# A change to a kernel

A Trainium2 kernel in raw Bass. Each change is traced through the code before it is run; then its result is given, and at the end why.

## The inputs

From the reference program:

~~~python
kernel_name = 'mk_flamingo_gated_d2_seqx_r8_b286d2'
~~~

The reference program's inputs, by name, type and shape:

~~~text
x: float32 [4, 256, 128]
ctx_512: float32 [4, 512, 64]
g_xattn: float32 [2]
g_ffn: float32 [2]
L0_xattn_Wk: float32 [128, 128]
L0_xattn_bk: float32 [128]
L0_xattn_Wq: float32 [128, 128]
L0_xattn_bq: float32 [128]
L0_xattn_Wv: float32 [128, 128]
L0_xattn_bv: float32 [128]
L0_xattn_Wck: float32 [64, 128]
L0_xattn_bck: float32 [128]
L0_xattn_Wcq: float32 [128, 128]
L0_xattn_bcq: float32 [128]
L0_xattn_Wcv: float32 [64, 128]
L0_xattn_bcv: float32 [128]
L0_xattn_Wp: float32 [128, 128]
L0_xattn_bp: float32 [128]
L0_ffn_gate_w: float32 [8, 128]
L0_ffn_wi_gate: float32 [8, 512, 128]
L0_ffn_wi_up: float32 [8, 512, 128]
L0_ffn_wo: float32 [8, 128, 512]
L1_xattn_Wq: float32 [128, 128]
L1_xattn_bq: float32 [128]
L1_xattn_Wk: float32 [64, 128]
L1_xattn_bk: float32 [128]
L1_xattn_Wv: float32 [64, 128]
L1_xattn_bv: float32 [128]
L1_ffn_Wg: float32 [8, 128]
L1_ffn_bg: float32 [8]
L1_ffn_w1: float32 [8, 256, 128]
L1_ffn_w2: float32 [8, 128, 128]
~~~

## The kernel

This version passes the check below. Parts that the changes do not touch are left out, as marked.

~~~python
from contextlib import ExitStack
import concourse.bass as bass
from concourse import mybir
F32 = mybir.dt.float32
BF16 = mybir.dt.bfloat16
U32 = mybir.dt.uint32
ALU = mybir.AluOpType
ACT = mybir.ActivationFunctionType
AX = mybir.AxisListType
P = 128
BANK = 512
EPS = 1e-5
CAPACITY_FACTOR = 1.25
# ... lines 14 to 17 left out
def flamingo_gated_kernel(nc, a, out):
    B, S, D = a["x"].shape
    SC, DC = a["ctx_512"].shape[1:]
    H = 16
    HD = D // H
    SCALE = float(HD) ** -0.5
    NT = B * S // P
    QT = S // P
    NC = B * SC // P
    CT = SC // P
    TOK = B * S
    E = a["L0_ffn_gate_w"].shape[0]
    NF0 = a["L0_ffn_wi_gate"].shape[1] // P
    NF1 = a["L1_ffn_w1"].shape[1] // 2 // P
    CAPACITY = max(int(TOK / E * CAPACITY_FACTOR), 1)
    assert D == P and QT == 2 and CT == 4 and NF1 == 1 and NF0 == 4 and E == 8 and HD == 8
    PAIR, PAR = H // 2, 2
    NPROD = len(Q_PART)
    GROUP = 64 // HD
    M_ROW = NPROD
    QW = 2 * S
    KW = S + SC
    XW = QW + KW
    HA = HD + 1
    QUAD = 4
# ... lines 43 to 47 left out
    with ctx:
        def sb(name, shape, dt=F32):
            return ctx.enter_context(nc.sbuf_tensor(name, shape, dt))
        def sem(name):
            return ctx.enter_context(nc.semaphore(name))
# ... lines 53 to 57 left out
        w_p = sb("w_p", [P, D])
# ... lines 59 to 66 left out
        b1_row = sb("b1_row", [1, D])
        b_col = sb("b_col", [P, 3])
        b1_col = sb("b1_col", [P, 1])
        b_v = sb("b_v", [DC + 1, D])
        b_p = sb("b_p", [P, D])
        b_g = sb("b_g", [P, E])
        gates = sb("gates", [P, 4])
        tanh_g = sb("tanh_g", [P, 4])
        gw_rows = sb("gw_rows", [E, 2, D])
        gw_t = sb("gw_t", [P, 2, E])
        ident = sb("ident", [P, P])
        ident_b = sb("ident_b", [P, P], BF16)
        mask_b = sb("mask_b", [P, P], BF16)
        upto_b = sb("upto_b", [P, P], BF16)
        ones_b = sb("ones_b", [P, KW], BF16)
        iota_e = sb("iota_e", [P, E])
# ... lines 83 to 88 left out
        h_rows = sb("h_rows", [P, NT, D + 1])
        h_sb = h_rows[:, :, 0:D]
        h_t = sb("h_t", [P, TOK])
# ... lines 92 to 116 left out
        y_sb, y_t = h_sb, h_t
        x1_sb = sb("x1_sb", [P, NT, D])
        c_sb = x1_sb[:, :, :].rearrange("p t (u d) -> p (t u) d", d=DC)
        lg = sb("lg", [P, NT, E])
        top = sb("top", [P, NT, 8])
        top_i = sb("top_i", [P, NT, 8], U32)
        top_f = sb("top_f", [P, 2, NT])
        gap = sb("gap", [P, NT])
        e_gap = sb("e_gap", [P, NT])
        w_top = sb("w_top", [P, 2, NT])
        pick = sb("pick", [P, 2, NT, E])
        pick_b = sb("pick_b", [P, 2, NT, E], BF16)
# ... lines 129 to 137 left out
        SLOTS = 2 * CAPACITY
# ... lines 139 to 141 left out
        ZROWS = E * SLOTS
        rows_in = nc.dram_tensor("rows_in", [ZROWS, D + 1], F32, kind="Internal").ap()
        rows_back = nc.dram_tensor("rows_back", [2 * TOK, D], F32, kind="Internal").ap()
        slot_base = sb("slot_base", [P, 2, NT])
        cnt = sb("cnt", [P, 2, NT])
        chosen = sb("chosen", [P, 2, NT, E])
        valid = sb("valid", [P, 2, NT])
        slot = sb("slot", [P, 2, NT])
        put_f = sb("put_f", [P, 2, NT])
        put_at = sb("put_at", [P, 2, NT], U32)
# ... lines 152 to 171 left out
        psum = ctx.enter_context(nc.psum_tensor("psum", [P, 8 * BANK], F32))
        def bank(i, n=1):
            return psum[:, i * BANK:(i + n) * BANK]
# ... lines 175 to 179 left out
        in_late = sem("in_late")
# ... lines 181 to 187 left out
        h_in = [sem(f"h_in{i}") for i in range(4)]
# ... lines 189 to 198 left out
        s1_free = sem("s1_free")
# ... lines 200 to 205 left out
        ot_in = sem("ot_in")
        o_full = sem("o_full")
        o_clear = sem("o_clear")
        rec_in = sem("rec_in")
# ... lines 210 to 217 stand in the diff
        x1_in = sem("x1_in")
        x3_in = sem("x3_in")
        x4_in = sem("x4_in")
        ht_full = [sem(f"ht_full{i}") for i in range(4)]
        ht_act = [sem(f"ht_act{i}") for i in range(4)]
        ht_dve = [sem(f"ht_dve{i}") for i in range(4)]
        lg_full = [sem(f"lg_full{i}") for i in range(2)]
        gap_in = [sem(f"gap_in{i}") for i in range(2)]
        e_gap_in = [sem(f"e_gap_in{i}") for i in range(2)]
        pick_in = sem("pick_in")
        zeroed = sem("zeroed")
        put_in = sem("put_in")
        back_in = sem("back_in")
        put_out = sem("put_out")
# ... lines 232 to 236 left out
        count_full = sem("count_full")
# ... lines 238 to 260 left out
        def linker(eng, s):
            count = [0]
            def link(ins):
                count[0] += 1
                ins.then_inc(s, 1)
                eng.wait_ge(s, count[0])
# ... lines 267 to 284 left out
        PP = PAIR // 2
        def units_of(part):
            first = PP * (part % 2)
# ... lines 288 to 292 left out
        pass1 = []
# ... lines 294 to 299 left out
        turn_at = {u[1]: i for i, u in enumerate(pass1) if u[0] == "turn"}
        split_after = {b: max(i for i, u in enumerate(pass1) if u[0] != "turn" and u[1] == b)
                       for b in range(NPART)}
        LEAD = N1 + 7
        def pass1_before(step):
            return min(len(pass1), LEAD + -(-step * (N1 + 1) // (3 * PP)))
        NHEAD = B * H
        def q_cols(kind):
            return kind * S
        def k_cols(kind):
# ... lines 310 to 317 stand in the diff
                    a["L0_ffn_wo"][e].rearrange("d (n f) -> d n f", f=P)]
        block = ctx.enter_context(nc.Block())
        O_BANK = 7
        TAKE_AT = 0
        N_ZERO = 2
        FAR = 1.0e6
# ... lines 324 to 326 left out
        N_IN_LATE = 11
        N_IN_WCK, N_IN_WQ, N_IN_W = 2, 6, 6
        UNITS1 = [(s, e) for s in range(NHT) for e in range(E)]
        CHOOSE_AFTER, WEIGH_AFTER = 2, 3
        HALF_AFTER = 1
# ... lines 332 to 338 stand in the diff
            for r in range(NPROD):
                yield every(qcat, b, r), parts[:, b, Q_PART[r], 0:QW]
        def lay_out_k(b, first, end):
            for r in range(NPROD):
                yield every(kcat, b, r)[:, :, first:end], parts[:, b, K_PART[r], QW + first:QW + end]
# ... lines 344 to 348 left out
        NG = NHEAD // QUAD
        STEPS = 3 * QUAD // 2
        TURN_AT = 1
        ROUNDS_AT = ((), (0, 1), (2,), (3,), (4,), (5,))
        s2_place, ot_place = {}, {}
        for step in range(STEPS * (NG + 1)):
# ... lines 355 to 365 left out
        def _(sp):
            x_in, c_in = a["x"].rearrange("b (t p) d -> p (b t) d", p=P), a["ctx_512"].rearrange("b (t p) d -> p (b t) d", p=P)
            sp.dma_start(x_sb[:, 0:QT, :], x_in[:, 0:QT, :]).then_inc(in_x[0], 16)
# ... lines 369 to 371 left out
            sp.dma_start(x_sb[:, QT:NT, :], x_in[:, QT:NT, :]).then_inc(in_x[1], 16)
            sp.dma_start(c_sb[:, CT:NC, :], c_in[:, CT:NC, :]).then_inc(in_ctx[1], 16)
            def pad(b):
                for r in (M_ROW, M_ROW + 1):
                    sp.dma_start(every(kcat, b, r), ones_b[:, :]).then_inc(pad_in[b], 16)
# ... lines 377 to 393 left out
            count = [0]
# ... lines 395 to 415 left out
            for n in range(NPART):
                sp.wait_ge(s1_free, turn_at[n] + 1)
                for par in range(PAR):
                    r = 3 * PP * 2 * par
                    first = 64 * par + M_ROW
# ... lines 421 to 440 left out
            for e in range(E):
                first = e * SLOTS
# ... lines 443 to 447 left out
            for e in range(E):
# ... lines 449 to 454 left out
                if e == E - 1:
# ... lines 456 to 458 left out
                    for s in range(NHT):
                        half = slice(s * TPH, (s + 1) * TPH)
# ... lines 461 to 468 left out
        def _(pool):
# ... lines 470 to 481 left out
            def rstd_group(i, first, end):
                tiles = slice(first, end)
                pool.wait_ge(stats_in[i], end)
                link(pool.tensor_scalar(ln_rstd[:, tiles], ln_mv[:, tiles, 1], EPS, None, ALU.add))
                pool.tensor_tensor(ln_rstd[:, tiles], ln_rstd[:, tiles], half_neg[:, tiles],
                                   ALU.pow).then_inc(rstd_in[i], 1)
            def rstd(i):
                for first, end in groups_of(i):
                    rstd_group(i, first, end)
# ... lines 491 to 515 left out
            for b in range(SPLIT_DVE, B):
# ... lines 517 to 519 left out
                pool.tensor_tensor(qk_r[:, b % 2, :], qk[:, b % 2, :], parts[:, b, 0, :],
                                   ALU.subtract).then_inc(rest_in, 1)
                pool.wait_ge(mid_in, b - SPLIT_DVE + 1)
                pool.tensor_tensor(parts[:, b, 2, :], qk_r[:, b % 2, :], parts[:, b, 1, :],
                                   ALU.subtract).then_inc(parts_in, 1)
            def normalise(n):
                pool.wait_ge(rec_in, n + 1)
                link(pool.tensor_tensor(o_n[:, n % 2].rearrange("p k h d -> p (k h) d"),
                                        o_sb[:, n % 2].rearrange("p k h d -> p (k h) d")[:, :, 0:HD],
                                        o_rec[:, n % 2].rearrange("p k h -> p (k h)").unsqueeze(2)
                                        .to_broadcast([P, 2 * QT * QUAD, HD]), ALU.mult))
                b, at = n // (H // QUAD), n % (H // QUAD) * QUAD * HD
                pool.tensor_tensor(y_sb[:, QT * b:QT * (b + 1), at:at + QUAD * HD],
                                   o_n[:, n % 2, 0:QT].rearrange("p t h d -> p t (h d)"),
                                   o_n[:, n % 2, QT:2 * QT].rearrange("p t h d -> p t (h d)"),
                                   ALU.add).then_inc(y_in, 1)
            def add_bias():
                pool.wait_ge(in_late, 16 * N_IN_LATE)
                pool.wait_ge(tanh_in, 1)
                link(pool.tensor_scalar(bp_g[:, :], b_p[:, :], tanh_g[:, 0:1], None, ALU.mult))
                pool.tensor_tensor(x1_sb[:, :, :], x_sb[:, :, :], bp_g[:, :].unsqueeze(1).to_broadcast([P, NT, D]),
                                   ALU.add).then_inc(xb_in, 1)
            for head in range(NHEAD):
                if head == 5 * QUAD:
                    add_bias()
                pool.wait_ge(p_in, s2_place[unit_of(head, 0)] + 1)
# ... lines 546 to 565 stand in the diff
                for t in range(NST):
                    m = ST_ROWS[t]
                    pool.indirect_dma_start(out=rows_back[:, :],
                                            out_offset=bass.IndirectOffsetOnAxis(ap=back_at[0:m, e, t:t + 1], axis=0),
                                            in_=eo[0:m, e % 2, t, :], in_offset=None, bounds_check=2 * TOK - 1,
                                            oob_is_err=False).then_inc(eo_out[e % 2], 16)
            rstd(2)
            rstd(3)
        @block.scalar
        def _(act):
            link = linker(act, act_step)
            count = [0]
            def load(dst, src):
                act.dma_start(dst, src).then_inc(in_w, 16)
                count[0] += 1
            act.dma_start(w_ck[0:DC, :], a["L0_xattn_Wck"]).then_inc(in_wck, 16)
            act.dma_start(w_ck[DC:DC + 1, :], a["L0_xattn_bck"].unsqueeze(0)).then_inc(in_wck, 16)
            for c, name in ((B_Q, "bq"), (B_CQ, "bcq"), (B_K, "bk")):
                act.dma_start(b_rows[c:c + 1, :], a["L0_xattn_" + name].unsqueeze(0)).then_inc(in_wq, 16)
            act.wait_ge(consts, 2)
            act.activation(table[:, :], half_neg[:, 0:1], ACT.Exp)
            def split_middle(b):
                act.wait_ge(rest_in, b + 1)
                act.activation(parts[:, b, 1, :], qk_r[:, b % 2, :], ACT.Copy).then_inc(mid_in, 1)
            for j, (kind, i) in enumerate(jobs):
# ... lines 591 to 605 left out
                src, dst = bank(job_bank[j]), qk[:, i % 2, :]
                if kind == "ct":
                    act.activation(c_t[0:DC, i * BANK:(i + 1) * BANK], src[0:DC, :], ACT.Copy).then_inc(job_act, 1)
# ... lines 609 to 620 left out
                elif kind == "v":
                    act.activation(v_aug[:, QT * i:QT * (i + 1), :, 0:HD],
                                   src[:, 0:QT * D].rearrange("p (t h d) -> p t h d", t=QT, h=H),
                                   ACT.Copy).then_inc(job_act, 1)
                elif kind == "cv":
                    act.activation(v_aug[:, NT + CT * i:NT + CT * (i + 1), :, 0:HD],
                                   src.rearrange("p (t h d) -> p t h d", t=CT, h=H), ACT.Copy).then_inc(job_act, 1)
                else:
                    act.activation(dst[:, QW + S:XW], src[:, :], ACT.Copy).then_inc(job_act, 1)
                    if i >= SPLIT_DVE:
                        act.wait_ge(job_act, taken_count(j))
                        act.activation(parts[:, i, 0, :], dst, ACT.Copy).then_inc(high_act, 1)
            act.wait_ge(in_w, 16 * N_IN_W)
            act.activation(tanh_g[:, :], gates[:, :], ACT.Tanh).then_inc(tanh_in, 1)
            def take_values(n):
# ... lines 636 to 638 left out
                act.activation(ot_sb[:, :], bank(O_BANK), ACT.Copy).then_inc(ot_in, 1)
# ... lines 640 to 645 left out
            def take_sums(n):
                act.wait_ge(o_full, n + 1)
                if n >= 2:
                    act.wait_ge(y_in, n - 1)
                act.activation(o_sb[:, n % 2], s2_bank(ot_place[n]).rearrange("p (k h c) -> p k h c", k=2 * QT, h=QUAD)
                               [:, :, :, 0:HA], ACT.Copy).then_inc(p_in, 1)
            for u in range(3 * NHEAD):
                head, w = 2 * (u // 6) + u % 2, (S + P if u % 6 < 2 else BANK)
# ... lines 654 to 656 left out
                if u >= NPT and u % (3 * QUAD) == 0:
                    act.wait_ge(pv_done, u // (3 * QUAD) - 1)
                act.activation(p_slots[u % NPT][:, 0:w], s2_bank(s2_place[u])[:, 0:w], ACT.Exp,
                               scale=SCALE).then_inc(p_in, 1)
                n, k = u // (3 * QUAD), u % (3 * QUAD)
                if k == TAKE_AT and n >= 2:
                    take_values(n - 2)
                if k == 2 * TURN_AT + 1 and n >= 2:
                    take_sums(n - 2)
            take_values(NG - 2)
# ... lines 667 to 679 stand in the diff
                act.wait_ge(tr_full[0], k + 1)
                if e >= 2:
                    act.wait_ge(dn_full[0], e - 1)
                act.activation(w_t[:, e % 2, j, :], bank(k % 2), ACT.Copy).then_inc(wt_in[0], 1)
            def routed_experts():
                def take_down(e):
# ... lines 686 to 688 left out
                    act.activation(eo[:, e % 2, 0:2], bank(6)[:, 0:2 * D].rearrange("p (t d) -> p t d", t=2), ACT.Copy)
                    act.activation(eo[0:ST_ROWS[2], e % 2, 2], bank(6)[0:ST_ROWS[2], 2 * D:3 * D],
                                   ACT.Copy).then_inc(dn_taken[0], 1)
# ... lines 692 to 704 left out
            def dense_experts():
                take_ht(3)
                act.activation(table[:, :], half_neg[:, 0:1], ACT.Silu)
                for i in range(len(UNITS1)):
                    act.wait_ge(gu_full[1], i + 1)
                    if i >= 2:
                        act.wait_ge(hh_in[1], i - 1)
# ... lines 712 to 721 stand in the diff
                if j < B:
                    act.activation(k1_t[:, j * BANK:(j + 1) * BANK], src, ACT.Copy).then_inc(kv1_act, 1)
# ... lines 724 to 729 stand in the diff
                act.wait_ge(tr_full[1], e + 1)
                act.activation(w1_t[:, e], bank(e % 2)[:, 0:3 * P].rearrange("p (m f) -> p m f", m=3),
                               ACT.Copy).then_inc(wt_in[1], 1)
            take_ht(2)
            for s in range(NHT):
                act.wait_ge(q1_full, s + 1)
                act.activation(q1_t[:, s, :], bank(4 + s), ACT.Identity,
                               bias=b1_col[:, :]).then_inc(q1_act, 1)
# ... lines 738 to 745 left out
        def _(dve):
# ... lines 747 to 753 left out
            def statistics(i, s, x):
                tiles = range(*groups_of(i)[s])
                for t in tiles:
                    ins = dve.bn_stats(ln_stats[:, t, :], x[:, t, :])
                link(ins)
                for t in tiles:
                    dve.bn_aggr(ln_mv[:, t, :], ln_stats[:, t, :]).then_inc(stats_in[i], 1)
            def normalise(i, s, x):
                dve.wait_ge(rstd_in[i], s + 1)
                for t in range(*groups_of(i)[s]):
                    dve.tensor_scalar(h_sb[:, t, :], x[:, t, :], ln_mv[:, t, 0:1], ln_rstd[:, t:t + 1],
                                      ALU.subtract, ALU.mult).then_inc(h_in[i], 1)
# ... lines 766 to 800 left out
            def split_max(n):
                dve.wait_ge(s1_free, split_after[n] + 1)
# ... lines 803 to 805 left out
                link(dve.tensor_tensor(nmax_r[:, :, :], whole, part[0], ALU.subtract))
                link(dve.tensor_copy(part[1], nmax_r[:, :, :]))
                dve.tensor_tensor(part[2], nmax_r[:, :, :], part[1], ALU.subtract).then_inc(split_in, 1)
            def divide(n):
                dve.wait_ge(p_in, ot_place[n] + 1)
                dve.reciprocal(o_rec[:, n % 2].rearrange("p k h -> p (k h)"),
# ... lines 812 to 819 stand in the diff
                if u[0] == "turn":
                    if u[1] >= 2:
                        dve.wait_ge(mrow_in[u[1] - 2], 16 * PAR)
                    dve.tensor_copy(nmax_t[:, u[1] % 2, :],
                                    src[0:2 * PAR * 3 * PP, 0:S // 2].bitcast(BF16)).then_inc(s1_free, 1)
                else:
# ... lines 826 to 829 left out
                    dve.tensor_reduce(dst[:, :, n * g:n * (g + 1)],
                                      src.rearrange("p (r q k) -> p r q k", r=PAR, q=n),
                                      AX.X, ALU.max, negate=True).then_inc(s1_free, 1)
                    if i == split_after[b]:
                        split_max(b)
                if i == 1:
                    wait_taken(dve, max(j for j in range(len(jobs)) if job_bank[j] == O_BANK))
# ... lines 837 to 877 stand in the diff
                link(dve.reciprocal(w_top[:, 0, :], w_top[:, 1, :]))
                link(dve.tensor_tensor(w_top[:, 1, :], w_top[:, 0, :], e_gap[:, :], ALU.mult))
            def combine():
                link(dve.tensor_tensor(pick[:, :, :, :].rearrange("p k t e -> p (k t) e"),
                                       pick[:, :, :, :].rearrange("p k t e -> p (k t) e"),
                                       w_top[:, :, :].rearrange("p k t -> p (k t)").unsqueeze(2)
                                       .to_broadcast([P, 2 * NT, E]), ALU.mult))
# ... lines 885 to 905 stand in the diff
            def ways_back():
                for e in range(E):
                    dve.wait_ge(xs_in[e], 16 * 2)
                for rows, tiles in ((slice(0, P), slice(0, 2)), (slice(0, ST_ROWS[2]), slice(2, NST))):
                    number = xs[rows, :, tiles, D]
                    f, n = back_f[rows, :, tiles], tiles.stop - tiles.start
                    link(dve.tensor_scalar(f, number, 0.0, FAR, ALU.is_equal, ALU.mult))
                    link(dve.tensor_tensor(f, f, number, ALU.add))
                    link(dve.tensor_tensor(f, f, rank_off[rows, tiles].unsqueeze(1)
                                           .to_broadcast([rows.stop, E, n]), ALU.add))
                    dve.tensor_copy(back_at[rows, :, tiles], f).then_inc(back_in, 1)
            def routed_experts():
                def take_rows(e):
                    dve.wait_ge(xt_full, e + 1)
                    dve.tensor_copy(xs_t[:, e % 2, :], bank(7)[:, 0:SLOTS]).then_inc(xt_in, 1)
                take_rows(0)
                for e in range(E):
                    for f in range(NF0):
# ... lines 924 to 927 left out
                        dve.tensor_tensor(hh[:, e % 2, f, 0:SLOTS], bank(3 + 2 * (i % 2))[:, 0:SLOTS],
                                          sg[:, i % 2, 0:SLOTS], ALU.mult).then_inc(hh_in[0], 1)
# ... lines 930 to 946 left out
            def dense_experts():
                def take_down(n):
# ... lines 949 to 952 left out
                    for t in range(TPH):
                        src, dst = bank(DN_BANK[n % 4])[:, t * P:(t + 1) * P], acc[:, s * TPH + t, :]
# ... lines 955 to 961 left out
                    if e == E - 1:
                        dve.wait_ge(dn_taken[1], n + 1)
                        half = slice(s * TPH, (s + 1) * TPH)
                        whole = "p t d -> p (t d)"
                        dve.scalar_tensor_tensor(out=x_sb[:, half, :].rearrange(whole),
                                                 in0=acc[:, half, :].rearrange(whole), scalar=tanh_g[:, 3:4],
                                                 in1=x1_sb[:, half, :].rearrange(whole),
                                                 op0=ALU.mult, op1=ALU.add).then_inc(x4_in, 1)
                for i in range(len(UNITS1)):
# ... lines 971 to 973 left out
                    dve.tensor_tensor(hh[:, i % 2, 0, :], bank(3 + 2 * (i % 2)), sg[:, i % 2, :],
                                      ALU.mult).then_inc(hh_in[1], 1)
                    if i == HALF_AFTER - 1:
                        normalise(3, 1, x1_sb)
                    if i == HALF_AFTER:
                        take_ht(3)
                    if i == CHOOSE_AFTER:
                        choose(1)
                    if i == WEIGH_AFTER:
                        weigh(1)
                        combine()
# ... lines 985 to 998 stand in the diff
            take_ht(2)
            def max1(t):
                dve.wait_ge(sc1_full, t + 1)
                dve.tensor_reduce(s1_nmax[:, t:t + 1], bank(t % 2), AX.X, ALU.max, negate=True).then_inc(nm1_in, 1)
            def add_values(t):
                dve.wait_ge(o1_full, t + 1)
                dve.scalar_tensor_tensor(out=x1_sb[:, t, :], in0=bank(4 + t % 2)[:, 0:D], scalar=s1_rec[:, t:t + 1],
                                         in1=x_sb[:, t, :], op0=ALU.mult, op1=ALU.add).then_inc(x3_in, 1)
                if t % TPH == TPH - 1:
# ... lines 1008 to 1026 left out
        def _(pe):
            pe.wait_ge(consts, 1)
            def project(j):
# ... lines 1030 to 1034 left out
                if kind == "xt":
                    for t in range(QT * i, QT * i + QT):
                        pe.wait_ge(h_in[0], t + 1)
# ... lines 1038 to 1060 left out
                elif kind == "v":
                    if i == 0:
                        pe.wait_ge(in_w, 16 * N_IN_W)
                    for t in range(QT):
                        tok = (QT * i + t) * P
# ... lines 1066 to 1069 left out
                else:
                    for t in range(CT):
                        tok = (CT * i + t) * P
# ... lines 1073 to 1077 left out
            def pass1_unit(i):
# ... lines 1079 to 1081 left out
                first = 2 * (i % 2)
                if u[0] == "turn":
                    pe.wait_ge(split_in, u[1] + 1)
                    for t in range(QT):
                        dst = bank(first)[0:2 * PAR * 3 * PP, t * P // 2:(t + 1) * P // 2].bitcast(BF16)
                        src = nmax_p[:, u[1] % 2, PAR * t:PAR * t + PAR].rearrange("p r c q -> p (r c q)")
# ... lines 1088 to 1104 left out
                for n in range(heads):
                    for par in range(PAR):
                        half = slice(64 * par, 64 * par + 64)
# ... lines 1108 to 1111 left out
                        elif kind == "late":
                            ins = pe.matmul(dst[:, n * S:(n + 1) * S], q[:, P:S], k[:, 0:S], start=False, stop=True,
                                            skip_group_check=True)
                        else:
                            ins = pe.matmul(dst[:, n * P:(n + 1) * P], q[:, 0:P], k[:, 0:P], start=False, stop=True,
                                            skip_group_check=True)
                ins.then_inc(s1_full, 1)
            def scores2(step):
                pair, part = step // 3, step % 3
                b, g = pair // PAIR, pair % PAIR
                place = s2_place[2 * step + 1]
# ... lines 1123 to 1126 left out
                for c in range(2):
                    for par in range(PAR):
                        half = slice(64 * par, 64 * par + 64)
# ... lines 1130 to 1140 left out
            def values(n, r):
                if r == 0:
                    if n >= 1:
                        pe.wait_ge(ot_in, n)
                    else:
                        pe.wait_ge(o_clear, 1)
                    pe.wait_ge(masked, QUAD * (n + 1))
                if r == 2:
                    pe.wait_ge(p_in, s2_place[3 * QUAD * (n + 1) - 1] + 1)
                for j in range(QUAD):
                    head = QUAD * n + j
                    b, h = head // H, head % H
                    if r < 2:
                        p = p_slots[unit_of(head, 0) % NPT][:, (0 if r == 0 else S):(S if r == 0 else S + P)]
                        cols, v = slice(r * P, S), QT * b + r
                    else:
                        c = r - 2
                        p = p_slots[unit_of(head, 1 + c // 2) % NPT][:, (c % 2) * S:(c % 2 + 1) * S]
                        cols, v = slice(S, 2 * S), NT + CT * b + c
                    ins = pe.matmul(bank(O_BANK)[32 * j:32 * j + HA, cols], v_aug[:, v, h, :], p,
                                    start=r in (0, 2), stop=r in (1, ROUNDS - 1), skip_group_check=True)
                if r == ROUNDS - 1:
                    ins.then_inc(pv_done, 1)
# ... lines 1164 to 1174 left out
            while done < pass1_before(0):
# ... lines 1176 to 1178 left out
                if done < N_TO_MIX:
                    project(N_FIRST + done)
                done += 1
# ... lines 1182 to 1187 stand in the diff
                    pass1_unit(done)
                    done += 1
                if n < NG:
                    scores2(step)
                if n >= 2 and k == TURN_AT:
                    turn_values(n - 2)
# ... lines 1194 to 1218 stand in the diff
                    ins = pe.transpose(bank(s)[:, t * P:(t + 1) * P], h_sb[:, s * TPH + t, :], ident[:, :])
                ins.then_inc(ht_full[i], 1)
# ... lines 1221 to 1233 stand in the diff
                    pe.wait_ge(raw_in[e % NRAW], 48 * (e // NRAW + 1))
                if k >= 2:
                    pe.wait_ge(wt_in[0], k - 1)
                for f in range(NF0):
                    ins = pe.transpose(bank(k % 2)[:, f * P:(f + 1) * P], raw[:, e % NRAW, j, f, :], ident[:, :])
# ... lines 1239 to 1279 left out
            def dense_experts():
# ... lines 1281 to 1290 left out
                for i, (s, e) in enumerate(UNITS1):
                    if e == 0:
                        pe.wait_ge([ht_act, ht_dve][s][3], 1)
# ... lines 1294 to 1296 left out
                        pe.wait_ge(hh_in[1], i - 1)
                    for m in range(2):
                        ins = pe.matmul(bank(2 + 2 * (i % 2) + m), w1_t[:, e, m, :],
                                        h_t[:, s * BANK:(s + 1) * BANK], start=True, stop=True)
# ... lines 1301 to 1315 stand in the diff
                if j >= 4:
                    pe.wait_ge(kv1_act, j - 3)
                dst = bank(KV1_BANK[j])
                if j < B:
                    ins = pe.matmul(dst, w1_k[:, :], c_t[:, j * SC:(j + 1) * SC], start=True, stop=True)
                else:
                    for c in range(CT):
                        tok = (CT * (j - B) + c) * P
# ... lines 1324 to 1336 stand in the diff
            routed_experts()
            pe.wait_ge(raw1_in, 16 * 3)
            for e in range(E):
                if e >= 2:
                    pe.wait_ge(wt_in[1], e - 1)
                for m in range(3):
                    ins = pe.transpose(bank(e % 2)[:, m * P:(m + 1) * P], raw1[:, e, m, :], ident[:, :])
# ... lines 1344 to 1347 left out
            for s in range(NHT):
                pe.wait_ge([ht_act, ht_dve][s][2], 1)
                pe.matmul(bank(4 + s), w1_q[:, :], h_t[:, s * BANK:(s + 1) * BANK],
                          start=True, stop=True).then_inc(q1_full, 1)
            def scores1(t):
                pe.wait_ge(q1_act, t // TPH + 1)
# ... lines 1354 to 1403 left out
~~~

## The check

Each version is built for the chip and then run in the instruction-level simulator with its race detector on. The run must end, and the outputs must be finite and agree with the reference within bounds. A version can fail by a data race, a semaphore race, a deadlock, NaN or inf, wrong values, a read of memory that it has not written, or a refusal by the build. The simulator fills memory that was never written with NaN and refuses most reads of bytes that still belong to an earlier tile.

## Change 1, to the kernel above

~~~diff
--- before.py
+++ after.py
@@ -210,8 +210,7 @@
         y_in = sem("y_in")
         xb_in = sem("xb_in")
         yt_full = sem("yt_full")
-        yt_act = sem("yt_act")
-        yt_dve = sem("yt_dve")
+        yt_in = sem("yt_in")
         gw_full = sem("gw_full")
         gw_in = sem("gw_in")
         proj_full = sem("proj_full")
@@ -310,8 +309,10 @@
             return kind * S
         NHT = TOK // BANK
         TPH = BANK // P
+        EARLY = 3 * QT
+        EARLY_AT = dict(rows=84, project=86, turn=92, router=94, count=98)
         def groups_of(i):
-            return ((0, 2), (2, 4), (4, 8)) if i == 0 else ((0, 4), (4, 8))
+            return {0: ((0, 2), (2, 4), (4, 8)), 1: ((0, EARLY), (EARLY, 8))}.get(i, ((0, 4), (4, 8)))
         def expert_weights(e):
             return [a["L0_ffn_wi_gate"][e].rearrange("(n f) d -> f n d", f=P),
                     a["L0_ffn_wi_up"][e].rearrange("(n f) d -> f n d", f=P),
@@ -332,7 +333,8 @@
         DN_BANK = [6, 7, 1, 0]
         def taken_after(i):
             return 0 if i < WEIGH_AFTER else min(i, 2 * (i - WEIGH_AFTER) + 1)
-        LG_BANK = [6, 0]
+        LG_BANK = [2, 0]
+        COUNT_BANK = [3, 7]
         def every(cat, b, r):
             return cat[r:P:GROUP, b]
         def lay_out_q(b):
@@ -546,20 +548,35 @@
                 diag = p_slots[unit_of(head, 0) % NPT].rearrange("p (c q) -> p c q", q=P)[:, 0:3:2, :]
                 pool.affine_select(out=diag, in_=diag, pattern=[[0, 2], [1, P]], compare_op=ALU.is_ge, fill=0.0,
                                    base=0, channel_multiplier=-1).then_inc(masked, 1)
-                if head % QUAD == QUAD - 1 and head >= 3 * QUAD:
+                if head % QUAD == QUAD - 1 and 3 * QUAD <= head < 3 * H + 2 * QUAD - 1:
                     normalise(head // QUAD - 3)
-            normalise(NHEAD // QUAD - 3)
-            normalise(NHEAD // QUAD - 2)
-            normalise(NHEAD // QUAD - 1)
-            rstd(1)
+                if head == 3 * H + 2 * QUAD - 1:
+                    normalise(NG - 6)
+                    normalise(NG - 5)
+                if head == 3 * H + 2 * QUAD + 1:
+                    normalise(NG - 4)
+                if head == 3 * H + 2 * QUAD + 3:
+                    rstd_group(1, *groups_of(1)[0])
+                if head == 3 * H + 3 * QUAD + 1:
+                    normalise(NG - 3)
+            def put(t, k):
+                pool.indirect_dma_start(out=rows_in[0:E * SLOTS, :],
+                                        out_offset=bass.IndirectOffsetOnAxis(ap=put_at[:, k, t:t + 1], axis=0),
+                                        in_=h_rows[:, t, :], in_offset=None, bounds_check=E * SLOTS - 1,
+                                        oob_is_err=False).then_inc(put_out, 16)
+            normalise(NG - 2)
             pool.wait_ge(zeroed, 16 * N_ZERO)
             pool.wait_ge(put_in, 1)
-            for t in range(NT):
+            for i in range(2 * EARLY):
+                if i == 3:
+                    normalise(NG - 1)
+                if i == 7:
+                    rstd_group(1, *groups_of(1)[1])
+                put(i // 2, i % 2)
+            pool.wait_ge(put_in, 2)
+            for t in range(EARLY, NT):
                 for k in range(2):
-                    pool.indirect_dma_start(out=rows_in[0:E * SLOTS, :],
-                                            out_offset=bass.IndirectOffsetOnAxis(ap=put_at[:, k, t:t + 1], axis=0),
-                                            in_=h_rows[:, t, :], in_offset=None, bounds_check=E * SLOTS - 1,
-                                            oob_is_err=False).then_inc(put_out, 16)
+                    put(t, k)
             pool.wait_ge(back_in, 2)
             for e in range(E):
                 pool.wait_ge(dn_taken[0], e + 1)
@@ -667,13 +684,11 @@
             take_sums(NG - 2)
             take_values(NG - 1)
             take_sums(NG - 1)
-            act.wait_ge(yt_full, 1)
-            act.activation(y_t[:, 0:BANK], bank(0), ACT.Copy).then_inc(yt_act, 1)
             def take_ht(i):
                 act.wait_ge(ht_full[i], 1)
                 act.activation(h_t[:, 0:BANK], bank(0), ACT.Copy).then_inc(ht_act[i], 1)
             def weigh(layer):
-                act.wait_ge(gap_in[layer], 1)
+                act.wait_ge(gap_in[layer], 2 - layer)
                 act.activation(e_gap[:, :], gap[:, :], ACT.Exp).then_inc(e_gap_in[layer], 1)
             def take_weights(e, j):
                 k = 3 * e + j
@@ -712,10 +727,8 @@
                     act.activation(sg[:, i % 2, :], bank(2 + 2 * (i % 2)), ACT.Silu).then_inc(sg_in[1], 1)
                     if i == WEIGH_AFTER:
                         weigh(1)
-            take_ht(1)
             for j in range(3):
                 take_weights(0, j)
-            weigh(0)
             for j in range(2 * B):
                 act.wait_ge(kv1_full, j + 1)
                 src = bank(KV1_BANK[j])
@@ -724,6 +737,7 @@
                 else:
                     dst = v1[:, CT * (j - B):CT * (j - B + 1), :]
                     act.activation(dst, src.rearrange("p (t d) -> p t d", t=CT), ACT.Copy).then_inc(kv1_act, 1)
+            weigh(0)
             routed_experts()
             act.activation(table[:, :], half_neg[:, 0:1], ACT.Exp)
             for e in range(E):
@@ -812,8 +826,11 @@
                                o_sb[:, n % 2].rearrange("p k h d -> p (k h) d")[:, :, HD]).then_inc(rec_in, 1)
             sums_after = {}
             for n in range(NHEAD // QUAD):
-                at = min(pass1_before(STEPS * (n + 2) + TURN_AT) + 1, len(pass1) - 1)
-                sums_after.setdefault(at, []).append(n)
+                at = pass1_before(STEPS * (n + 2) + TURN_AT) + 1
+                if at < len(pass1):
+                    sums_after.setdefault(at, []).append(n)
+            n_divided = sum(len(x) for x in sums_after.values())
+            assert n_divided == NG - 5
             for i, u in enumerate(pass1):
                 dve.wait_ge(s1_full, i + 1)
                 src = bank(2 * (i % 2), 2)
@@ -837,41 +854,39 @@
                     dve.memset(bank(O_BANK), 0.0).then_inc(o_clear, 1)
                 for n in sums_after.get(i, ()):
                     divide(n)
-            dve.wait_ge(yt_full, 2)
-            dve.tensor_copy(y_t[:, BANK:TOK], bank(1)).then_inc(yt_dve, 1)
-            dve.wait_ge(gw_full, 1)
-            dve.tensor_copy(gw_t[:, :, :], bank(4)[:, 0:2 * E].rearrange("p (l e) -> p l e", l=2))
-            dve.tensor_copy(b1_col[:, :], bank(4)[:, 2 * E:2 * E + 1]).then_inc(gw_in, 1)
-            dve.wait_ge(xb_in, 1)
-            for s in range(NHT):
-                half = x1_sb[:, s * TPH:(s + 1) * TPH, :].rearrange("p t d -> p (t d)")
-                dve.wait_ge(proj_full, s + 1)
-                dve.scalar_tensor_tensor(out=half, in0=bank(2 + s), scalar=tanh_g[:, 0:1], in1=half,
+            def take_rows_turned(dst, full, taken, pieces):
+                for n, (number, place, first, end) in enumerate(pieces):
+                    dve.wait_ge(full, number)
+                    dve.tensor_copy(dst[:, first * P:end * P], bank(place)[:, 0:(end - first) * P]).then_inc(taken, 1)
+            def add_projected(number, place, first, end):
+                rows = x1_sb[:, first:end, :].rearrange("p t d -> p (t d)")
+                dve.wait_ge(proj_full, number)
+                dve.scalar_tensor_tensor(out=rows, in0=bank(place)[:, 0:(end - first) * P], scalar=tanh_g[:, 0:1], in1=rows,
                                          op0=ALU.mult, op1=ALU.add).then_inc(x1_in, 1)
             def take_ht(i):
                 dve.wait_ge(ht_full[i], 2)
                 dve.tensor_copy(h_t[:, BANK:TOK], bank(1)).then_inc(ht_dve[i], 1)
-            def choose(layer):
-                dve.wait_ge(lg_full[layer], 1)
-                src = bank(LG_BANK[layer])[:, 0:NT * E].rearrange("p (t e) -> p t e", t=NT)
+            def choose(layer, group=0, first=0, end=NT):
+                tiles, n = slice(first, end), end - first
+                dve.wait_ge(lg_full[layer], group + 1)
+                src = bank(LG_BANK[layer])[:, first * E:end * E].rearrange("p (t e) -> p t e", t=n)
                 if layer == 0:
-                    link(dve.tensor_copy(lg[:, :, :], src))
+                    link(dve.tensor_copy(lg[:, tiles, :], src))
                 else:
-                    link(dve.tensor_tensor(lg[:, :, :], src, b_g[:, :].unsqueeze(1).to_broadcast([P, NT, E]), ALU.add))
-                for t in range(NT):
+                    link(dve.tensor_tensor(lg[:, tiles, :], src, b_g[:, :].unsqueeze(1).to_broadcast([P, n, E]), ALU.add))
+                for t in range(first, end):
                     ins = dve.max(top[:, t, :], lg[:, t, :])
                 link(ins)
-                dve.tensor_tensor(gap[:, :], top[:, :, 1], top[:, :, 0], ALU.subtract).then_inc(gap_in[layer], 1)
-                for t in range(NT):
+                dve.tensor_tensor(gap[:, tiles], top[:, tiles, 1], top[:, tiles, 0], ALU.subtract).then_inc(gap_in[layer], 1)
+                for t in range(first, end):
                     ins = dve.max_index(top_i[:, t, :], top[:, t, :], lg[:, t, :])
                 link(ins)
-                link(dve.tensor_copy(top_f[:, :, :], top_i[:, :, 0:2].rearrange("p t k -> p k t")))
-                link(dve.tensor_tensor(pick[:, :, :, :].rearrange("p k t e -> p (k t) e"),
-                                       iota_e[:, :].unsqueeze(1).to_broadcast([P, 2 * NT, E]),
-                                       top_f[:, :, :].rearrange("p k t -> p (k t)").unsqueeze(2)
-                                       .to_broadcast([P, 2 * NT, E]), ALU.is_equal))
+                link(dve.tensor_copy(top_f[:, :, tiles], top_i[:, tiles, 0:2].rearrange("p t k -> p k t")))
+                link(dve.tensor_tensor(pick[:, :, tiles, :],
+                                       iota_e[:, :].unsqueeze(1).unsqueeze(1).to_broadcast([P, 2, n, E]),
+                                       top_f[:, :, tiles].unsqueeze(3).to_broadcast([P, 2, n, E]), ALU.is_equal))
                 if layer == 0:
-                    dve.tensor_copy(pick_b[:, :, :, :], pick[:, :, :, :]).then_inc(pick_in, 1)
+                    dve.tensor_copy(pick_b[:, :, tiles, :], pick[:, :, tiles, :]).then_inc(pick_in, 1)
             def weigh(layer):
                 dve.wait_ge(e_gap_in[layer], 1)
                 link(dve.tensor_scalar(w_top[:, 1, :], e_gap[:, :], 1.0, None, ALU.add))
@@ -885,21 +900,24 @@
                 link(dve.tensor_tensor(comb[:, :, :], pick[:, 0, :, :], pick[:, 1, :, :], ALU.add))
             def flat(x):
                 return x[:, :, :].rearrange("p k t -> p (k t)")
-            def route():
-                link(dve.scalar_tensor_tensor(out=flat(slot_base), in0=flat(top_f), scalar=float(SLOTS),
-                                              in1=flat(slot_base), op0=ALU.mult, op1=ALU.add))
-                dve.wait_ge(count_full, 1)
-                link(dve.tensor_tensor(chosen[:, :, :, :].rearrange("p k t e -> p (k t e)"),
-                                       bank(7)[:, 0:2 * NT * E],
-                                       pick[:, :, :, :].rearrange("p k t e -> p (k t e)"), ALU.mult))
-                link(dve.tensor_reduce(flat(cnt), chosen[:, :, :, :].rearrange("p k t e -> p (k t) e"),
-                                       AX.X, ALU.add))
-                dve.tensor_scalar(flat(valid), flat(cnt), float(CAPACITY) + 0.5, None, ALU.is_le)
-                link(dve.tensor_tensor(flat(slot), flat(slot_base), flat(cnt), ALU.add))
-                link(dve.scalar_tensor_tensor(out=flat(put_f), in0=flat(valid), scalar=-FAR, in1=flat(slot),
+            def route(group, first, end):
+                n = end - first
+                def of(x):
+                    return x[:, :, first:end]
+                link(dve.scalar_tensor_tensor(out=of(slot_base), in0=of(top_f), scalar=float(SLOTS),
+                                              in1=of(slot_base), op0=ALU.mult, op1=ALU.add))
+                dve.wait_ge(count_full, group + 1)
+                link(dve.tensor_tensor(chosen[:, :, first:end, :],
+                                       bank(COUNT_BANK[group])[:, 0:2 * n * E].rearrange("p (k t e) -> p k t e", k=2, t=n),
+                                       pick[:, :, first:end, :], ALU.mult))
+                link(dve.tensor_reduce(of(cnt), chosen[:, :, first:end, :], AX.X, ALU.add))
+                dve.tensor_scalar(of(valid), of(cnt), float(CAPACITY) + 0.5, None, ALU.is_le)
+                link(dve.tensor_tensor(of(slot), of(slot_base), of(cnt), ALU.add))
+                link(dve.scalar_tensor_tensor(out=of(put_f), in0=of(valid), scalar=-FAR, in1=of(slot),
                                               op0=ALU.mult, op1=ALU.add))
-                link(dve.tensor_scalar(flat(put_f), flat(put_f), FAR, None, ALU.add))
-                dve.tensor_copy(flat(put_at), flat(put_f)).then_inc(put_in, 1)
+                link(dve.tensor_scalar(of(put_f), of(put_f), FAR, None, ALU.add))
+                dve.tensor_copy(of(put_at), of(put_f)).then_inc(put_in, 1)
+            def weigh_routed():
                 weigh(0)
                 link(dve.tensor_tensor(flat(w_top), flat(w_top), flat(valid), ALU.mult))
                 link(dve.tensor_scalar(flat(w_top), flat(w_top), tanh_g[:, 2:3], None, ALU.mult))
@@ -985,14 +1003,33 @@
                     for n in range(taken_after(i - 1), taken_after(i)):
                         take_down(n)
                 take_down(len(UNITS1) - 1)
-            for s in range(NHT):
-                dve.wait_ge(x1_in, s + 1)
-                statistics(1, s, x1_sb)
-            for s in range(NHT):
-                normalise(1, s, x1_sb)
-            take_ht(1)
-            choose(0)
-            route()
+            divide(NG - 5)
+            take_rows_turned(y_t, yt_full, yt_in, ((1, 0, 0, 4), (2, 1, 4, EARLY)))
+            divide(NG - 4)
+            dve.wait_ge(xb_in, 1)
+            add_projected(1, 2, 0, 4)
+            add_projected(2, 3, 4, EARLY)
+            dve.wait_ge(gw_full, 1)
+            dve.tensor_copy(gw_t[:, :, :], bank(3)[:, 2 * P:2 * P + 2 * E].rearrange("p (l e) -> p l e", l=2))
+            dve.tensor_copy(b1_col[:, :], bank(3)[:, 2 * P + 2 * E:2 * P + 2 * E + 1]).then_inc(gw_in, 1)
+            dve.wait_ge(x1_in, 2)
+            statistics(1, 0, x1_sb)
+            normalise(1, 0, x1_sb)
+            divide(NG - 3)
+            take_rows_turned(h_t, ht_full[1], ht_dve[1], ((1, 0, 0, 4), (2, 1, 4, EARLY)))
+            choose(0, 0, 0, EARLY)
+            divide(NG - 2)
+            route(0, 0, EARLY)
+            divide(NG - 1)
+            take_rows_turned(y_t, yt_full, yt_in, ((3, 0, EARLY, NT),))
+            add_projected(3, 1, EARLY, NT)
+            dve.wait_ge(x1_in, 3)
+            statistics(1, 1, x1_sb)
+            normalise(1, 1, x1_sb)
+            take_rows_turned(h_t, ht_full[1], ht_dve[1], ((3, 0, EARLY, NT),))
+            choose(0, 1, EARLY, NT)
+            route(1, EARLY, NT)
+            weigh_routed()
             routed_experts()
             for s in range(NHT):
                 normalise(2, s, x_sb)
@@ -1182,6 +1219,57 @@
             for j in range(N_FIRST + done, len(jobs)):
                 project(j)
             wait_taken(pe, len(jobs) - 1)
+            def turn_rows(src, ready, full, place, first, end):
+                for t in range(first, end):
+                    ready(t)
+                    ins = pe.transpose(bank(place)[:, (t - first) * P:(t - first + 1) * P], src[:, t, :], ident[:, :])
+                ins.then_inc(full, 1)
+            def y_ready(t):
+                pe.wait_ge(y_in, H // QUAD * (t // QT + 1))
+            def h_ready(t):
+                pe.wait_ge(h_in[1], t + 1)
+            def project_rows(number, place, first, end):
+                pe.wait_ge(yt_in, number)
+                for t in range(first, end):
+                    ins = pe.matmul(bank(place)[:, (t - first) * P:(t - first + 1) * P], y_t[:, t * P:(t + 1) * P], w_p[:, :],
+                                    start=True, stop=True)
+                ins.then_inc(proj_full, 1)
+            def route_rows(taken, first, end):
+                pe.wait_ge(ht_dve[1], taken)
+                for t in range(first, end):
+                    ins = pe.matmul(bank(LG_BANK[0])[:, t * E:(t + 1) * E], h_t[:, t * P:(t + 1) * P], gw_t[:, 0, :],
+                                    start=True, stop=True)
+                ins.then_inc(lg_full[0], 1)
+            def count_rows(group, first, end):
+                pe.wait_ge(pick_in, group + 1)
+                n = end - first
+                dst = bank(COUNT_BANK[group])[:, 0:2 * n * E].rearrange("p (k t e) -> p k t e", k=2, t=n)
+                pe.matmul(dst, upto_b[:, :], pick_b[:, :, first:end, :], start=True, stop=False, skip_group_check=True)
+                for d in range(1, end):
+                    skip = max(d - first, 0)
+                    ins = pe.matmul(dst[:, :, skip:n, :], ones_b[:, 0:P], pick_b[:, :, first + skip - d:end - d, :],
+                                    start=False, stop=(d == end - 1), skip_group_check=True)
+                ins.then_inc(count_full, 1)
+            def route_early(step):
+                if step == EARLY_AT["rows"]:
+                    pe.wait_ge(s1_free, len(pass1))
+                    turn_rows(y_sb, y_ready, yt_full, 0, 0, 4)
+                    turn_rows(y_sb, y_ready, yt_full, 1, 4, EARLY)
+                elif step == EARLY_AT["project"]:
+                    pe.wait_ge(in_late, 16 * N_IN_LATE)
+                    for layer in range(2):
+                        pe.transpose(bank(3)[:, 2 * P + layer * E:2 * P + (layer + 1) * E], gw_rows[:, layer, :], ident[0:E, 0:E])
+                    pe.transpose(bank(3)[:, 2 * P + 2 * E:2 * P + 2 * E + 1], b1_row[:, :], ident[0:1, 0:1]).then_inc(gw_full, 1)
+                    project_rows(1, 2, 0, 4)
+                    project_rows(2, 3, 4, EARLY)
+                elif step == EARLY_AT["turn"]:
+                    turn_rows(h_sb, h_ready, ht_full[1], 0, 0, 4)
+                    turn_rows(h_sb, h_ready, ht_full[1], 1, 4, EARLY)
+                elif step == EARLY_AT["router"]:
+                    pe.wait_ge(gw_in, 1)
+                    route_rows(2, 0, EARLY)
+                elif step == EARLY_AT["count"]:
+                    count_rows(0, 0, EARLY)
             for step in range(STEPS * (NG + 1)):
                 n, k = step // STEPS, step % STEPS
                 while done < pass1_before(step):
@@ -1194,25 +1282,11 @@
                 if n >= 1:
                     for r in ROUNDS_AT[k]:
                         values(n - 1, r)
+                route_early(step)
             turn_values(NG - 1)
-            pe.wait_ge(in_late, 16 * N_IN_LATE)
             pe.wait_ge(p_in, ot_place[NG - 1] + 1)
-            for layer in range(2):
-                pe.transpose(bank(4)[:, layer * E:(layer + 1) * E], gw_rows[:, layer, :], ident[0:E, 0:E])
-            pe.transpose(bank(4)[:, 2 * E:2 * E + 1], b1_row[:, :], ident[0:1, 0:1]).then_inc(gw_full, 1)
-            pe.wait_ge(s1_free, len(pass1))
-            for s in range(NHT):
-                for t in range(TPH):
-                    pe.wait_ge(y_in, H // QUAD * ((s * TPH + t) // QT + 1))
-                    ins = pe.transpose(bank(s)[:, t * P:(t + 1) * P], y_sb[:, s * TPH + t, :], ident[:, :])
-                ins.then_inc(yt_full, 1)
-            for s in range(NHT):
-                pe.wait_ge([yt_act, yt_dve][s], 1)
-                for t in range(TPH):
-                    tok = (s * TPH + t) * P
-                    ins = pe.matmul(bank(2 + s)[:, t * P:(t + 1) * P], y_t[:, tok:tok + P], w_p[:, :],
-                                    start=True, stop=True)
-                ins.then_inc(proj_full, 1)
+            turn_rows(y_sb, y_ready, yt_full, 0, EARLY, NT)
+            project_rows(3, 1, EARLY, NT)
             def transpose_half(i, s):
                 for t in range(TPH):
                     pe.wait_ge(h_in[i], s * TPH + t + 1)
@@ -1221,13 +1295,12 @@
             def transpose_h(i):
                 for s in range(NHT):
                     transpose_half(i, s)
-            def router(layer):
-                pe.wait_ge(gw_in, 1)
+            def router():
                 for t in range(NT):
-                    pe.wait_ge((ht_act if t < TPH else ht_dve)[1 + 2 * layer], 1)
-                    ins = pe.matmul(bank(LG_BANK[layer])[:, t * E:(t + 1) * E], h_t[:, t * P:(t + 1) * P], gw_t[:, layer, :],
+                    pe.wait_ge((ht_act if t < TPH else ht_dve)[3], 1)
+                    ins = pe.matmul(bank(LG_BANK[1])[:, t * E:(t + 1) * E], h_t[:, t * P:(t + 1) * P], gw_t[:, 1, :],
                                     start=True, stop=True)
-                ins.then_inc(lg_full[layer], 1)
+                ins.then_inc(lg_full[1], 1)
             def transpose_weights(e, j):
                 k = 3 * e + j
                 if j == 0:
@@ -1301,15 +1374,15 @@
                     ins.then_inc(gu_full[1], 1)
                     if i == HALF_AFTER:
                         transpose_half(3, 1)
-                        router(1)
+                        router()
                     elif i == HALF_AFTER + 1:
                         for n in range(i):
                             go_down(n)
                     elif i > HALF_AFTER + 1:
                         go_down(i - 1)
                 go_down(len(UNITS1) - 1)
-            transpose_h(1)
-            router(0)
+            turn_rows(h_sb, h_ready, ht_full[1], 0, EARLY, NT)
+            route_rows(3, EARLY, NT)
             for j in range(3):
                 transpose_weights(0, j)
             def context(j):
@@ -1324,13 +1397,7 @@
                         ins = pe.matmul(dst[:, c * P:(c + 1) * P], c_t[:, tok:tok + P], w1_v[:, :],
                                         start=True, stop=True)
                 ins.then_inc(kv1_full, 1)
-            pe.wait_ge(pick_in, 1)
-            dst = bank(7)[:, 0:2 * NT * E].rearrange("p (k t e) -> p k t e", k=2, t=NT)
-            pe.matmul(dst, upto_b[:, :], pick_b[:, :, :, :], start=True, stop=False, skip_group_check=True)
-            for d in range(1, NT):
-                ins = pe.matmul(dst[:, :, d:NT, :], ones_b[:, 0:P], pick_b[:, :, 0:NT - d, :],
-                                start=False, stop=(d == NT - 1), skip_group_check=True)
-            ins.then_inc(count_full, 1)
+            count_rows(1, EARLY, NT)
             for j in range(2 * B):
                 context(j)
             pe.wait_ge(kv1_act, 2 * B)
~~~

### Trace

1. Hunks in order.
- H1: `yt_act`, `yt_dve` become one `yt_in`.
- H2: `EARLY` = 6, `EARLY_AT`; `groups_of(1)` = (0,6),(6,8).
- H3: `LG_BANK[0]` 6→2; `COUNT_BANK` = [3,7].
- H4: pool reorders `normalise`, splits `rstd(1)`, splits puts on `put_in` 1, 2.
- H5: act drops the `y_t` copy; `weigh(0)` waits `gap_in[0]` ≥ 2.
- H6, H7: act drops `take_ht(1)`; `weigh(0)` moves after the kv1 loop.
- H8: dve in-loop `divide` limited; assert `n_divided == NG - 5`.
- H9: `take_rows_turned`, `add_projected`, grouped `choose`.
- H10: grouped `route`, `weigh_routed`.
- H11: new dve sequence; `gw_t`, `b1_col` read from bank 3.
- H12: pe helpers, `route_early` on banks 0–3.
- H13–H16: pe tail for tiles 6–7 (banks 0, 1, 2, 7); `router()` layer 1 only.

2. Numbers. NT = 8, B = 4, NHEAD = 64, NG = 16, STEPS = 6, steps 0..101. `turn_values(m)` is at step 6(m+2)+1 and `take_sums(m)` follows u = 12(m+2)+3. N1, NPART and `pass1` are left out, so the assert (divides 0..10 in the loop) cannot be evaluated. `s2_bank`, `KV1_BANK` and `turn_values` are left out too.

3. Pool counts. The condition 12 ≤ head < 55, head%4 = 3 gives heads 15..51, normalise(0..9). Head 55 gives 10, 11; head 57 gives 12; head 61 gives 13; 14 and 15 follow the loop. All sixteen come once and in order, so `y_in` keeps its meaning.

4. Deadlock at step 84? The first `turn_rows` needs `y_in` 4, 8; the second needs 12, so normalise(11) at head 55. Head 55 needs its unit-0 exp, u = 163, step 81. divide(11) needs take_sums(11), after u = 159 and `turn_values(11)` at step 79. Both precede step 84 on PE. values(13) at step 85 needs `masked` 56, incremented before those normalises.

5. Step 86. `yt_in` 1, 2 come from dve just after divide(11). dve then does divide(12): take_sums(12) sits after u = 171 (step 85), needs `o_full` 13 (step 85) and `y_in` 11. All are met. Pool heads 56, 57 use u = 168, 169, scored at step 84 before `route_early(84)`.

6. Step 92. `h_in[1]` 1..6 needs `rstd_group(1,0,6)` at head 59 (u = 175, step 87) and `stats_in[1]` ≥ 6 after `x1_in` 2 (step 86). values(14) at step 91 needs `masked` 60; head 59's select precedes the rstd. Step 94 needs `ht_dve[1]` 2, after divide(13): take_sums(13) follows u = 183 and turn at step 91, `y_in` 12. Step 98 needs `pick_in` 1 from step 94's logits. values(15) at step 97 needs `masked` 64, past normalise(13) at head 61, which needs only divide(13). divide(14) needs step 97; `route(0)` needs step 98. No cycle appears.

7. Tail. Pool: normalise(14), `put_in` 1, normalise(15) needs divide(15), after `route(0)`; take_sums(15) needs `y_in` 14. `rstd_group(1,6,8)` needs `stats_in[1]` 8 through `y_in` 16, `yt_full` 3, `proj_full` 3. Act's `weigh(0)` waits `gap_in[0]` 2, given in `choose(0,1)`, before `weigh_routed` needs it. The chain resolves.

8. Aliased SBUF. `y_sb` is `h_sb`: dve's normalise of tiles 0–5 follows `yt_full` 2, so PE has read them; pool writes tiles 6–7 only from n = 12, and dve overwrites them after `yt_full` 3. `y_t` is `h_t`: the h copy follows `proj_full` 2 and 3. Puts read `h_rows` after `put_in`, behind the linked route chain that follows normalise.

9. Banks 0, 1. Step 84 waits `s1_free` = len(pass1). Step 92 waits `h_in[1]`, which follows dve's y copies. The tail y transpose into bank 0 follows the `ht_dve[1]` 2 wait of step 94. `project_rows(3,1)` follows the same wait. The tail h transpose follows `h_in[1]` 7, after the `yt_in` 3 copy. `transpose_weights(0,·)` writes banks 0, 1, 0 after `route_rows(3)` waited `ht_dve[1]` 3, which follows `add_projected(3,1)` through linked dve steps.

10. Bank 2. `route_rows(2,0,6)` writes columns 0:48 after `ht_dve[1]` 2, later than `add_projected(1)`. `route_rows(3,6,8)` writes 48:64; `choose(0,0)`'s read preceded `pick_in` 1, awaited at step 98. Single start/stop matmuls overwrite, so no accumulation is lost.

11. Bank 3 at step 86: can PE write while dve reads? PE writes columns 256:273 (`gw_full`), then columns 0:256 in `project_rows(2,3,4,6)`. dve reads 256:273 only after `add_projected(2)` waited `proj_full` 2. The Trainium skill, "PSUM — Partial Sum Buffer", states that `first_mm` clears bits, not data, so the gw columns survive. `count_rows(0)` writes 0:96 after `pick_in` 1 and `gw_in`. A collision is by bank and quadrant, whatever the columns, so the later user matters: `route(0)` reads bank 3 before the `ht_dve[1]` 3 increment, which PE awaits before any `context(j)`.

12. Bank 7 (`O_BANK`). `count_rows(1)` waits `pick_in` 2; PE earlier waited `p_in` for take_sums(15), which follows take_values(15) on act. `route(1)` reads it while PE runs `context(j)`; whether `KV1_BANK` avoids 7 lies in omitted lines. `xt_full` writes come after the puts, hence after `put_in` 2.

13. Count arithmetic. Group 0: skip = d, source tiles 0:6−d, destination d:6. Group 1, n = 2: d = 1..6 give skip 0, source 6−d:8−d, so tile 6 collects 5..0 and tile 7 collects 6..1; d = 7 gives skip 1, source 0:1 into tile 7. With `upto_b` on the own tile, the prefix is complete. `pick_b` tiles 0–5 remain intact.

14. Operand legality. The `is_equal` and `chosen` operands have three free dims plus partition; the skill's SBUF page describes a 4-D operand layout. `of(x)` gives two free dims for `scalar_tensor_tensor`, [2, n] with step 8, all starting at partition 0. One PSUM input per dve instruction holds. Whether the builder limits dims for these forms, the Trainium skill does not say.

15. Same-engine neighbours on dve. `dve.wait_ge(x1_in, 2)` and `3` order statistics after `add_projected`. `of(valid)` is unlinked, but the next `link` waits on a later dve instruction before `put_f` reads it. `divide(n)` rewrites `o_rec[n%2]`; take_sums(n) waited `y_in` n−1. `e_gap` reads all of `gap` after both groups. `weigh_routed` changes `w_top` only.

16. Semaphore meanings. `yt_full`, `ht_full[1]`, `proj_full`, `count_full`, `lg_full[0]` have only PE as incrementer, with matmuls completing in order; `yt_in`, `ht_dve[1]`, `put_in`, `gap_in[0]`, `pick_in` have only dve. Removed waits: `in_late`, `s1_free` and `gw_in` reappear in `route_early`; `ht_act[1]` has no remaining waiter. `tanh_g` on dve is ordered through `xb_in`.

17. Weighing. No printed line yields a race, cycle or wrong count. The riskiest new access is bank 3 holding projection, gate rows and counts during attention, closed by `proj_full` 2, `gw_in` and `pick_in` 1. Residual risk lies in the assert and omitted bank maps. The forecast is a pass.

Verdict before the run: it passes the check (chance of passing: 66 in 100).

### Result

The version passed the check. It also gave the right result on a Trainium2 chip.

## Why change 1 passed

A near version failed with a data race:

~~~text
PsumBankConflict: PSUM bank conflict (core 0): DVE READ(psum) and the earlier PE WRITE(psum) both use PSUM bank 3, partitions 0-31, and nothing orders them: the earlier instruction is PE instruction #1212 and engine DVE is only synchronized with PE instructions through #1206.
Prior Instruction I-4067 :  PE Matmult out=[dt.float32@psum_set+1664:[[4096, 128], [1, 128]]] in=[dt.float32@w_p_set:[[128, 128], [1, 128]], dt.float32@h_t_set+640:[[1024, 128], [1, 128]]] start_tensor_calc=True stop_tensor_calc=True tile_size=(128, 128) tile_position=(0, 0)  update:S[proj_full]++1
[cut]
~~~

From that version to this one:

~~~diff
--- before.py
+++ after.py
@@ -1007,10 +1007,10 @@
             take_rows_turned(y_t, yt_full, yt_in, ((1, 0, 0, 4), (2, 1, 4, EARLY)))
             divide(NG - 4)
+            dve.wait_ge(xb_in, 1)
+            add_projected(1, 2, 0, 4)
+            add_projected(2, 3, 4, EARLY)
             dve.wait_ge(gw_full, 1)
             dve.tensor_copy(gw_t[:, :, :], bank(3)[:, 2 * P:2 * P + 2 * E].rearrange("p (l e) -> p l e", l=2))
             dve.tensor_copy(b1_col[:, :], bank(3)[:, 2 * P + 2 * E:2 * P + 2 * E + 1]).then_inc(gw_in, 1)
-            dve.wait_ge(xb_in, 1)
-            add_projected(1, 2, 0, 4)
-            add_projected(2, 3, 4, EARLY)
             dve.wait_ge(x1_in, 2)
             statistics(1, 0, x1_sb)
~~~

The tightest place is PSUM bank 3, which at step 86 takes the gate-row transposes (columns 256:273, `gw_full`) and then `project_rows(2, 3, 4, EARLY)` (columns 0:256, `proj_full` 2). The columns are disjoint, but the Trainium skill, "PSUM — Partial Sum Buffer", states that two engines on one bank × quadrant collide whatever the columns. `dve.wait_ge(gw_full, 1)` covers only the transposes. What orders the `gw_t` and `b1_col` copies is `add_projected(2, 3, 4, EARLY)` standing before them: its `dve.wait_ge(proj_full, number)` with number 2 passes only after PE's last bank-3 matmul of step 86. PE's next bank-3 write, `count_rows(0, 0, EARLY)`, follows `pe.wait_ge(gw_in, 1)` and `pick_in` 1.

The near version put those copies ahead of `add_projected`. The message names I-4067: PSUM offset 1664 = 3·512 + 128, `h_t` offset 640 = tile 5, incrementing `proj_full`, so the last matmul of that `project_rows`. DVE was synchronized only through #1206; the six matmuls of tiles 0–5 fill #1207 to #1212, so #1206 fits the `gw_full` transpose. The DVE reader is cut from the message; the only printed DVE reads of bank 3 that stand behind `gw_full` without `proj_full` 2 are the `gw_t` and `b1_col` copies. Before the change these rows sat in bank 4, apart from projection banks 2 and 3. A chip run of the near version: not run.

The trace in hindsight. The forecast was right. Step 11 decided it: it asked whether PE writes bank 3 while dve reads, closed it with `proj_full` 2, and cited the bank × quadrant rule; step 17 named the same access as riskiest. The pass settles the open doubts: the assert `n_divided == NG - 5` held (step 2), `KV1_BANK` did not clash with `route(1)`'s read of bank 7 (step 12), and the three-free-dim operands built (step 14). Steps 2 and 12 rested on left-out lines; steps 4–6 assumed the left-out `s2_place`, `unit_of` and `turn_values` maps, and banks 0–3 being clear of `s2_bank` was never shown.

To carry over. When small results are packed into spare columns of a PSUM bank that PE goes on writing, check that the reader's waits cover PE's last write to that bank, not only the write of its own columns, and that PE's next write waits for the read.
